# A change to a kernel

A Trainium2 kernel in raw Bass. Each change is traced through the code before it is run; then its result is given, and at the end why.

## The kernel

This version passes the check below. Parts that the changes do not touch are left out, as marked.

~~~python
import numpy as np
from contextlib import ExitStack, contextmanager
import concourse.bass as bass
from concourse import mybir
F32 = mybir.dt.float32
F16 = mybir.dt.float16
I32 = mybir.dt.int32
BF16 = mybir.dt.bfloat16
ALU = mybir.AluOpType
ACT = mybir.ActivationFunctionType
AX = mybir.AxisListType
P = 128
B, S, D = 32, 64, 256
# ... lines 14 to 16 left out
SUBS = 4
# ... lines 18 to 22 left out
        self.sem = core.sem(name)
        self.per = per
    def at(self, i, k):
        return i * self.per + (self.per + k)
# ... lines 27 to 55 left out
        self.ps = ctx.enter_context(nc.psum_tensor("ps", [P, 8, 512], F32))
# ... lines 57 to 59 left out
        self.ident = base.take([P, P], F32)
# ... lines 61 to 126 left out
def spread(ap, n):
    return ap.unsqueeze(len(ap.shape)).broadcast_to([*ap.shape, n])
# ... lines 129 to 133 left out
def credit(eng, *tallies):
    for t in tallies:
        eng.sem_inc(t.sem, t.per)
def product(nc, out, stationary, moving, start, stop, group=True):
    pairs = [(a, b) for x, a in enumerate(stationary) for y, b in enumerate(moving) if x + y < 2]
    for n, (a, b) in enumerate(pairs):
        last = nc.tensor.matmul(out, a, b, start=start and n == 0, stop=stop and n == len(pairs) - 1,
                                skip_group_check=not group)
    return last
ATTN_HEADS, ATTN_HD = 16, 128
# ... lines 144 to 167 left out
def attn_stage(core, w, jobs=(), first=0):
    nc, ps = core.nc, core.ps
    Q, K, V, SC, T, O, A = 0, 1, 2, 3, 4, 5, (6, 7)
    region = Region(core, AT_ATTN)
    sb = lambda shape, dt=F32: region.take(shape, dt)
    bias, bo = sb([P, 3, ATTN_HEADS]), sb([P, D])
# ... lines 174 to 179 left out
    top, total, inv = (sb([P, 2, SUBS]) for _ in range(3))
    shift, e = (sb([P, 2, SUBS, S]) for _ in range(2))
    prob = sb([P, 2, SUBS, P])
# ... lines 183 to 185 left out
    sem = lambda name: core.sem("attn_" + name)
# ... lines 187 to 191 left out
    tally = lambda name, per: Tally(core, "attn_" + name, per)
# ... lines 193 to 197 left out
    maxed, shifted, summed, inverse = (tally(c, ATTN_HEADS) for c in ("maxed", "shifted", "summed", "inverse"))
    exped = tally("exped", ATTN_HEADS)
    probs = tally("probs", 2 * ATTN_HEADS)
# ... lines 201 to 204 left out
    o_lo = tally("o_lo", ATTN_HEADS)
    projected = tally("projected", ATTN_HEADS)
    added = tally("added", SUBS)
    raw = w.raw(core)
    with nc.Block() as block:
# ... lines 210 to 304 left out
        def _(act):
# ... lines 306 to 311 left out
            def body(i, alive):
                for t in range(ATTN_HEADS):
# ... lines 314 to 332 left out
                    if alive(h):
# ... lines 334 to 336 left out
                        nc.scalar.activation(oT[0][:, h % 2, :], ps[:, O, :], ACT.Identity, bias=bias[:, 2, hh:hh + 1]).then_inc(o_hi.sem, 1)
            steps(act, body)
        @block.vector
        def _(dve):
# ... lines 341 to 348 left out
            for t in range(TILES + lag):
# ... lines 350 to 353 left out
                if t >= lag:
# ... lines 355 to 357 left out
                    nc.vector.tensor_tensor(x_all[1][part], ps[:, (Q, K, V, SC)[c % ATTN_RING], 0:D].rearrange("p (k q) -> p k q", q=P),
                                            x_all[0][part], ALU.subtract).then_inc(s_lo, 1)
            dve.wait_ge(s_lo, TILES)
            dve.wait_ge(s_small, ATTN_SMALL)
            def body(i, alive):
                for t in range(ATTN_HEADS):
# ... lines 364 to 370 left out
                    if alive(h):
                        dve.wait_ge(scored.sem, scored.at(i, h + 1))
                        nc.vector.tensor_reduce(top[:, h % 2, :], scores[:, h % 2], AX.X, ALU.max).then_inc(maxed.sem, 1)
                        dve.wait_ge(maxed.sem, maxed.at(i, h + 1))
                        dve.wait_ge(exped.sem, exped.at(i, h - 1))
                        nc.vector.tensor_tensor(shift[:, h % 2], scores[:, h % 2], spread(top[:, h % 2, :], S), ALU.subtract).then_inc(shifted.sem, 1)
                        dve.wait_ge(exped.sem, exped.at(i, h + 1))
                        dve.wait_ge(probs.sem, probs.at(i, 2 * h - 2))
                        nc.vector.tensor_reduce(total[:, h % 2, :], e[:, h % 2], AX.X, ALU.add).then_inc(summed.sem, 1)
                        dve.wait_ge(summed.sem, summed.at(i, h + 1))
                        nc.vector.reciprocal(inv[:, h % 2, :], total[:, h % 2, :]).then_inc(inverse.sem, 1)
                    if alive(t):
# ... lines 383 to 385 left out
                        nc.vector.tensor_scalar(kT[:, h % 2, :], ps[:, K, :], bias[:, 1, h:h + 1], None, ALU.add).then_inc(k_kept.sem, 1)
                    h = t - 3
                    if alive(h):
# ... lines 389 to 391 left out
                        nc.vector.scalar_tensor_tensor(out=oT[1][:, h % 2, :], in0=ps[:, O, :], scalar=bias[:, 2, hh:hh + 1], in1=oT[0][:, h % 2, :],
                                                       op0=ALU.add, op1=ALU.subtract).then_inc(o_lo.sem, 1)
                    if alive(t - 4) and t == 3:
                        dve.wait_ge(s_biased, TILES)
                        dve.wait_ge(projected.sem, projected.at(i, 0))
                        for s in range(SUBS):
                            xs = core.x[:, (i - 1) * SUBS + s, :]
                            nc.vector.tensor_tensor(xs, ps[:, A[s // 2], s % 2 * D:(s % 2 + 1) * D], xs, ALU.add).then_inc(added.sem, 1)
                        for s in range(SUBS):
                            dve.wait_ge(added.sem, added.before(i, s + 1))
# ... lines 402 to 404 left out
        def _(pool):
            credit(pool, probs)
            nc.gpsimd.memset(prob[:, :, :, :], 0.0).then_inc(s_cleared, 1)
            pool.wait_ge(s_cleared, 1)
            def make(j):
                src, sc, dst = raw[j]
# ... lines 411 to 414 left out
                nc.gpsimd.tensor_tensor(dst, a, b, ALU.mult).then_inc(s_made, 1)
# ... lines 416 to 420 left out
            for i in range(STEPS + 1):
                alive = (lambda k: k >= 0) if i == 0 else (lambda k: k < 0) if i == STEPS else (lambda k: True)
                for t in range(ATTN_HEADS):
                    h = t - 1
                    if done < len(raw):
                        if alive(h - 1):
                            pool.wait_ge(probs.sem, probs.at(i, 2 * h))
# ... lines 428 to 431 left out
                    if alive(h):
                        pool.wait_ge(inverse.sem, inverse.at(i, h + 1))
                        pool.wait_ge(turned.sem, turned.at(i, h - 1))
                        for b in range(2):
                            r = slice(b * S, (b + 1) * S)
                            nc.gpsimd.tensor_tensor(prob[r, h % 2, :, b * S:(b + 1) * S], e[r, h % 2], spread(inv[r, h % 2, :], S),
                                                    ALU.mult).then_inc(probs.sem, 1)
                    if i == 0:
                        if alive(h):
                            pool.wait_ge(probs.sem, probs.at(i, 2 * h + 2))
# ... lines 442 to 445 left out
                    if 1 <= i < STEPS and later < len(jobs):
                        pool.wait_ge(probs.sem, probs.at(i, 2 * h + 2))
# ... lines 448 to 450 left out
CROSS_HEADS, CROSS_KVH, CROSS_HD = 16, 4, 128
CROSS_REP = CROSS_HEADS // CROSS_KVH
CROSS_GW = CROSS_REP * CROSS_HD
CROSS_SCALE = 1.0 / float(np.sqrt(CROSS_HD))
CROSS_RMS_EPS = 1e-6
CROSS_UNITS = SUBS * CROSS_KVH
CROSS_TURNS = 2 + CROSS_KVH
CROSS_NORMS = 2 * CROSS_KVH + CROSS_HEADS
CROSS_KEYS = 2 * S
class CrossWeights:
    def __init__(self, region):
        self.q = [region.take([P, KD, CROSS_HEADS * CROSS_HD], F16) for p in range(2)]
        self.kv = [region.take([P, 4, KD, CROSS_KVH * CROSS_HD], F16) for p in range(2)]
# ... lines 464 to 474 left out
def cross_stage(core, w, jobs=(), first=0):
    nc, ps = core.nc, core.ps
    QP, KVP, TQ, SC, PT, O, ACC, LNB = range(8)
    tally = lambda name, per: Tally(core, "x_" + name, per)
    xn = tally("xn", SUBS)
    xn_turned = tally("xn_turned", SUBS)
    x_hi = tally("x_hi", SUBS)
    x_lo = tally("x_lo", SUBS)
    c_hi, c_lo = tally("c_hi", SUBS), tally("c_lo", SUBS)
    kv_ready, q_ready = tally("kv_ready", CROSS_UNITS), tally("q_ready", CROSS_UNITS)
    kv_kept, q_kept = tally("kv_kept", CROSS_UNITS), tally("q_kept", CROSS_UNITS)
    squared = tally("squared", SUBS * CROSS_TURNS)
    summed = tally("summed", SUBS * CROSS_TURNS)
# ... lines 488 to 497 stand in the diff
    mixed, o_hi, o_lo = tally("mixed", CROSS_UNITS), tally("o_hi", CROSS_UNITS), tally("o_lo", CROSS_UNITS)
    projected = tally("projected", CROSS_UNITS)
    added = tally("added", SUBS)
    s_ctx = [core.sem("x_ctx0"), core.sem("x_ctx1")]
# ... lines 502 to 504 left out
    with ExitStack() as own:
        def sb(name, shape, dt):
            return region.take(shape, dt)
# ... lines 508 to 510 left out
        root = sb("root", [P, 3, CROSS_NORMS], F32)
        qs = sb("qs", [P, 2, CROSS_KVH, CROSS_GW], F32)
        ks = sb("ks", [P, 2, CROSS_KVH * CROSS_HD], F32)
        cRaw = sb("cRaw", [P, 2, KD, P], F32)
        v = sb("v", [P, SUBS, 2, CROSS_KVH * CROSS_HD], F32)
        square = sb("square", [P, 2, CROSS_GW], F32)
        sums, rms = sb("sums", [P, 2, CROSS_NORMS], F32), sb("rms", [P, 2, CROSS_NORMS], F32)
# ... lines 518 to 532 stand in the diff
            return ([0, 1], [2], [3, 4], [5])[g]
        def unit(t, lag):
            k = t - lag
            return k, k // CROSS_KVH, k % CROSS_KVH
        @block.sync
        def _(sp):
            for n, name in enumerate(("cos", "sin", "L0_xattn_q_norm_w", "L0_xattn_k_norm_w")):
                sp.dma_start(raw[:, n, :], core.ins[name]).then_inc(s_const, 16)
            sp.dma_start(maskf[:, :], core.ins["mask"]).then_inc(s_const, 16)
            stage_weights(core, sp, jobs, first)
        @block.tensor
        def _(pe):
            credit(pe, xn_turned, kv_ready, q_ready, turned, scored, p_turned, mixed, projected)
            def body(i, alive):
                for t in range(CROSS_UNITS):
                    k, s, g = unit(t, L_TURN)
                    if alive(k) and g == 0:
                        pe.wait_ge(xn.sem, xn.at(i, s + 1))
                        pe.wait_ge(x_lo.sem, x_lo.at(i, s))
                        for c in range(KD):
                            last = nc.tensor.transpose(ps[:, LNB, c * P:(c + 1) * P], xnorm[:, s % 2, c * P:(c + 1) * P], core.ident[:, :])
                        last.then_inc(xn_turned.sem, 1)
                    k, s, g = unit(t, L_PROJ)
                    if alive(k):
                        src = cT if g % 2 == 0 else xT
                        if g == 0:
                            pe.wait_ge(c_lo.sem, c_lo.at(i, s + 1))
                            pe.wait_ge(x_lo.sem, x_lo.at(i, s + 1))
# ... lines 561 to 565 left out
                        pe.wait_ge(squared.sem, squared.at(i, CROSS_TURNS * s + min(g, 2) + g))
                        for c in range(KD):
                            last = product(nc, ps[:, QP, :], [q[:, s % 2, c, :] for q in xT], [q[:, c, g * CROSS_GW:(g + 1) * CROSS_GW] for q in w.q], c == 0, c == KD - 1)
                        last.then_inc(q_ready.sem, 1)
                    k, s, g = unit(t, L_SCORE)
# ... lines 571 to 578 stand in the diff
                                last = nc.tensor.matmul(ps[:, SC, c * CROSS_KEYS:(c + 1) * CROSS_KEYS], qT[:, k % 2, b, r * P:(r + 1) * P],
                                                        kT[:, s % 2, g, b, :], start=False, stop=True, skip_group_check=True)
                        last.then_inc(scored.sem, 1)
                    k, s, g = unit(t, L_MIX)
                    if alive(k):
                        pe.wait_ge(pT_kept.sem, pT_kept.at(i, k + 1))
                        pe.wait_ge(o_lo.sem, o_lo.at(i, k))
                        for b in range(2):
                            last = nc.tensor.matmul(ps[:, O, b * CROSS_REP * S:(b + 1) * CROSS_REP * S], v[:, s % SUBS, b, g * CROSS_HD:(g + 1) * CROSS_HD],
# ... lines 588 to 590 left out
                    if alive(k):
                        pe.wait_ge(probs.sem, probs.at(i, k + 1))
                        pe.wait_ge(pT_kept.sem, pT_kept.at(i, k))
                        for c in range(4):
                            last = nc.tensor.transpose(ps[:, PT, c * P:(c + 1) * P], prob[:, k % 2, c, :], core.ident[:, :])
                        last.then_inc(p_turned.sem, 1)
                    k, s, g = unit(t, L_FLIP)
# ... lines 598 to 604 stand in the diff
                            last.then_inc(turned.sem, 1)
                    k, s, g = unit(t, L_OUT)
                    if alive(k):
                        pe.wait_ge(o_lo.sem, o_lo.at(i, k + 1))
                        if g == 0:
                            pe.wait_ge(added.sem, added.at(i, s))
                        for r in range(CROSS_REP):
                            last = product(nc, ps[:, ACC, 0:D], [q[:, k % 2, r, :] for q in oT], [q[:, g * CROSS_REP + r, :] for q in w.out],
                                           g == 0 and r == 0, g == CROSS_KVH - 1 and r == CROSS_REP - 1)
                        last.then_inc(projected.sem, 1)
                    k, s, g = unit(t, L_FLIP)
# ... lines 616 to 622 stand in the diff
                            last.then_inc(turned.sem, 1)
            steps(pe, body)
        @block.scalar
        def _(act):
            credit(act, x_hi, kv_kept, q_kept, squared, turn_kept, exped, pT_kept, o_hi)
            def body(i, alive):
                for t in range(CROSS_UNITS):
                    k, s, g = unit(t, L_TURN)
                    if alive(k) and g == 0:
                        act.wait_ge(xn_turned.sem, xn_turned.at(i, s + 1))
                        act.wait_ge(q_ready.sem, q_ready.at(i, CROSS_KVH * (s - 1)))
                        nc.scalar.activation(xT[0][:, s % 2], ps[:, LNB, 0:D].rearrange("p (c q) -> p c q", c=KD), ACT.Copy).then_inc(x_hi.sem, 1)
                    k, s, g = unit(t, L_PROJ)
                    if alive(k):
                        act.wait_ge(kv_ready.sem, kv_ready.at(i, k + 1))
                        if g < 2:
                            n = CROSS_TURNS * s + 2 * g
                            act.wait_ge(roped.sem, roped.at(i, CROSS_TURNS * (s - 1) + g + 1))
                            nc.scalar.activation(ks[:, g, :], ps[:, KVP, :], ACT.Copy)
                            act.wait_ge(summed.sem, summed.at(i, n - 1))
                            nc.scalar.activation(square[:, n % 2, :], ps[:, KVP, :], ACT.Square, scale=CROSS_SCALE).then_inc(squared.sem, 1)
                            act.wait_ge(squared.sem, squared.at(i, n + 1))
                            act.sem_inc(kv_kept.sem, 1)
                        else:
                            half = g - 2
                            act.wait_ge(mixed.sem, mixed.at(i, CROSS_KVH * (s - 3)))
                            nc.scalar.activation(v[half * S:(half + 1) * S, s % SUBS, 0, :], ps[0:S, KVP, :], ACT.Copy)
                            nc.scalar.activation(v[half * S:(half + 1) * S, s % SUBS, 1, :], ps[S:P, KVP, :], ACT.Copy).then_inc(kv_kept.sem, 1)
                        act.wait_ge(q_ready.sem, q_ready.at(i, k + 1))
                        n = CROSS_TURNS * s + min(g + 1, 2) + g
                        act.wait_ge(roped.sem, roped.at(i, CROSS_TURNS * (s - 2) + g + 3))
                        nc.scalar.activation(qs[:, s % 2, g, :], ps[:, QP, :], ACT.Copy).then_inc(q_kept.sem, 1)
                        act.wait_ge(summed.sem, summed.at(i, n - 1))
# ... lines 656 to 664 stand in the diff
                        act.wait_ge(projected.sem, projected.at(i, k - 1))
                        nc.scalar.activation(oT[0][:, k % 2].rearrange("p r (b q) -> p b r q", b=2),
                                             ps[:, O, :].rearrange("p (b r q) -> p b r q", b=2, r=CROSS_REP), ACT.Copy).then_inc(o_hi.sem, 1)
                    k, s, g = unit(t, L_PTURN)
# ... lines 669 to 673 left out
                    if alive(k):
                        for u in turns_at(g):
                            n = CROSS_TURNS * s + u
                            act.wait_ge(turned.sem, turned.at(i, n + 1))
                            if u < 2:
                                act.wait_ge(scored.sem, scored.at(i, CROSS_KVH * (s - 1)))
                                nc.scalar.activation(kT[:, s % 2, :, :, u * S:(u + 1) * S],
                                                     ps[:, TQ, :].rearrange("p (g b m) -> p g b m", g=CROSS_KVH, b=2), ACT.Copy).then_inc(turn_kept.sem, 1)
                            else:
                                kq = CROSS_KVH * s + u - 2
                                act.wait_ge(scored.sem, scored.at(i, kq - 1))
                                nc.scalar.activation(qT[:, kq % 2].rearrange("p b (r q) -> p r b q", r=CROSS_REP),
                                                     ps[:, TQ, :].rearrange("p (r b q) -> p r b q", r=CROSS_REP, b=2), ACT.Copy).then_inc(turn_kept.sem, 1)
            steps(act, body)
# ... lines 688 to 694 stand in the diff
                for n in range(2):
                    nc.vector.tensor_tensor(table[:, n, 0, :], raw[:, 0, :], raw[:, 2 + n, :], ALU.mult)
# ... lines 697 to 703 stand in the diff
                for t in range(CROSS_UNITS):
                    k, s, g = unit(t, 0)
                    if alive(k) and g == 0:
                        dve.wait_ge(xn_turned.sem, xn_turned.at(i, s - 1))
                        normalise(core, dve, xnorm[:, s % 2, :], i * SUBS + s).then_inc(xn.sem, 1)
# ... lines 709 to 711 left out
                    if alive(k):
                        for u in turns_at(g):
                            n = CROSS_TURNS * s + u
# ... lines 715 to 717 left out
                            dve.wait_ge(joined.sem, joined.at(i, n - 1))
                            a4, b4, s4 = (q.rearrange("p (r d) -> p r d", d=CROSS_HD) for q in (ropeA[:, n % 4, :], ropeB[:, n % 2, :], src))
                            if u == 0:
                                last = nc.vector.tensor_tensor(a4, s4, raw[:, 3, :].unsqueeze(1).broadcast_to([P, CROSS_REP, CROSS_HD]), ALU.mult)
                            else:
                                nc.vector.tensor_tensor(a4, s4, tab[:, 0, :].unsqueeze(1).broadcast_to([P, CROSS_REP, CROSS_HD]), ALU.mult)
                                for a, b in ((0, half), (half, 0)):
                                    last = nc.vector.tensor_tensor(b4[:, :, a:a + half], s4[:, :, b:b + half],
                                                                   tab[:, 1, a:a + half].unsqueeze(1).broadcast_to([P, CROSS_REP, half]), ALU.mult)
                            last.then_inc(roped.sem, 1)
                    k, s, g = unit(t, L_SCORE)
                    if alive(k):
                        sc = ps[:, SC, :].rearrange("p (c m) -> p c m", c=4)
# ... lines 731 to 738 stand in the diff
                        nc.vector.tensor_tensor(xT[1][:, s % 2], ps[:, LNB, 0:D].rearrange("p (c q) -> p c q", c=KD),
                                                xT[0][:, s % 2], ALU.subtract).then_inc(x_lo.sem, 1)
                    k, s, g = unit(t, L_PROJ)
                    if alive(k):
                        for n, row in {0: [(0, 0), (1, 2)], 1: [(2, 1), (3, 3)], 2: [(4, 4)], 3: [(5, 5)]}[g]:
                            dve.wait_ge(squared.sem, squared.at(i, CROSS_TURNS * s + n + 1))
                            if n == 0:
                                dve.wait_ge(rooted.sem, rooted.at(i, RSQRT_STEPS * (s - 1)))
                            nc.vector.tensor_reduce(sums[:, s % 2, row * CROSS_KVH:(row + 1) * CROSS_KVH],
# ... lines 748 to 754 stand in the diff
                        dve.wait_ge(o_hi.sem, o_hi.at(i, k + 1))
                        nc.vector.tensor_tensor(oT[1][:, k % 2].rearrange("p r (b q) -> p b r q", b=2),
                                                ps[:, O, :].rearrange("p (b r q) -> p b r q", b=2, r=CROSS_REP),
                                                oT[0][:, k % 2].rearrange("p r (b q) -> p b r q", b=2), ALU.subtract).then_inc(o_lo.sem, 1)
                    k, s, g = unit(t, L_SCORE)
                    if alive(k):
                        dve.wait_ge(exped.sem, exped.at(i, k + 1))
                        dve.wait_ge(probs.sem, probs.at(i, k - 1))
                        nc.vector.tensor_reduce(total[:, k % 2, :], e[:, k % 2], AX.X, ALU.add).then_inc(totalled.sem, 1)
                        dve.wait_ge(totalled.sem, totalled.at(i, k + 1))
                        nc.vector.reciprocal(inv[:, k % 2, :], total[:, k % 2, :]).then_inc(inverse.sem, 1)
                    k, s, g = unit(t, L_OUT)
                    if alive(k) and g == CROSS_KVH - 1:
                        dve.wait_ge(projected.sem, projected.at(i, k + 1))
                        tile = core.x[:, i * SUBS + s, :]
                        nc.vector.tensor_tensor(tile, ps[:, ACC, 0:D], tile, ALU.add).then_inc(added.sem, 1)
                        dve.wait_ge(added.sem, added.at(i, s + 1))
                        measure(core, dve, i * SUBS + s)
# ... lines 773 to 779 stand in the diff
            load_context(0)
            load_context(1)
            for i in range(STEPS + 1):
                alive = (lambda k: k >= 0) if i == 0 else (lambda k: k < 0) if i == STEPS else (lambda k: True)
                for t in range(CROSS_UNITS):
                    k, s, g = unit(t, L_ROPE)
                    if alive(k):
                        if g == 0:
                            pool.wait_ge(rooted.sem, rooted.at(i, RSQRT_STEPS * (s + 1)))
                        for u in turns_at(g):
                            n = CROSS_TURNS * s + u
                            pool.wait_ge(roped.sem, roped.at(i, n + 1))
                            a = ropeA[:, n % 4, :]
                            if u > 0:
                                nc.gpsimd.tensor_tensor(a, a, ropeB[:, n % 2, :], ALU.add).then_inc(joined.sem, 1)
# ... lines 795 to 802 stand in the diff
                        pool.wait_ge(p_turned.sem, p_turned.at(i, k - 1))
                        nc.gpsimd.tensor_tensor(prob[:, k % 2], e[:, k % 2], spread(inv[:, k % 2, :], CROSS_KEYS), ALU.mult).then_inc(probs.sem, 1)
                    k, s, g = unit(t, 0)
                    if alive(k) and g == 0:
# ... lines 807 to 809 left out
                        pool.wait_ge(kv_ready.sem, kv_ready.at(i, CROSS_KVH * (s - 1)))
                        pool.sem_inc(core.passed, 1)
                        nc.gpsimd.tensor_copy(cT[0][:, s % 2], src).then_inc(c_hi.sem, 1)
                        pool.wait_ge(c_hi.sem, c_hi.at(i, s + 1))
                        nc.gpsimd.tensor_tensor(cT[1][:, s % 2], src, cT[0][:, s % 2], ALU.subtract).then_inc(c_lo.sem, 1)
                        if tile + 2 < TILES:
                            pool.wait_ge(c_lo.sem, c_lo.at(i, s + 1))
                            load_context(tile + 2)
                    if i < STEPS:
                        a, b = (len(jobs) * (i * CROSS_UNITS + t + c) // (STEPS * CROSS_UNITS) for c in (0, 1))
# ... lines 820 to 839 left out
def ffn_stage(core, w, jobs=(), first=0):
    nc, ps = core.nc, core.ps
    G, U, ACC, R = (0, 1), (2, 3), (4, 5), 6
    region = Region(core, AT_FFN)
    sb = lambda shape, dt=F32: region.take(shape, dt)
# ... lines 845 to 853 left out
    sem = lambda name: core.sem("ffn_" + name)
    s_settled, s_normed, s_turned, s_xhi, s_xlo = (sem(c) for c in ("stats", "normed", "turned", "xhi", "xlo"))
    s_gate, s_up, s_silu, s_h, s_mag = (sem(c) for c in ("gate", "up", "silu", "h", "mag"))
    s_beats, s_votes, s_kept, s_hi, s_lo, s_down, s_added = (sem(c) for c in ("beats", "votes", "kept", "hi", "lo", "down", "added"))
    BEATS, VOTES = 4, 7
    with nc.Block() as block:
# ... lines 860 to 863 left out
        def _(pool):
            def norm(j):
                pool.wait_ge(s_turned, KD * j)
                for s in range(SUBS):
                    tile = j * SUBS + s
                    nc.gpsimd.tensor_scalar(xnorm[:, s, :], core.x[:, tile, :], core.meanvar[:, tile, 0:1], core.rstd[:, tile, :],
                                            ALU.subtract, ALU.mult).then_inc(s_normed, 1)
            pool.wait_ge(s_settled, 1)
            norm(0)
            for e in range(FFN_UNITS + FFN_LAG):
# ... lines 874 to 876 left out
                if 0 <= k < FFN_UNITS:
                    pool.wait_ge(s_hi, k + 1)
                    nc.gpsimd.tensor_tensor(hT[1][:, k % FFN_MEMBERS], h[:, k // FFN_MEMBERS % 2, k % FFN_MEMBERS], hT[0][:, k % FFN_MEMBERS],
                                            ALU.subtract).then_inc(s_lo, 1)
# ... lines 881 to 884 left out
        def _(dve):
            settle(core, dve, "ffn")
            dve.drain().then_inc(s_settled, 1)
            def x_lo(j, c):
                dve.wait_ge(s_xhi, KD * j + c + 1)
                nc.vector.tensor_tensor(xT[1][:, j % 2, c], ps[:, R, :], xT[0][:, j % 2, c], ALU.subtract).then_inc(s_xlo, 1)
            def gated(k):
# ... lines 892 to 896 left out
                nc.vector.tensor_tensor(h[:, k // FFN_MEMBERS % 2, k % FFN_MEMBERS], ps[:, U[k % 2], :], silu[:, k % 2], ALU.mult).then_inc(s_h, 1)
# ... lines 898 to 912 left out
            def vote(g):
# ... lines 914 to 916 left out
                nc.vector.tensor_tensor(votes[:, 1], w0[:, 1], b0[:, 0], ALU.subtract).then_inc(s_votes, 1)
                nc.vector.tensor_tensor(votes[:, 2], b0[:, 1], w1[:, 0], ALU.subtract).then_inc(s_votes, 1)
                nc.vector.tensor_tensor(votes[:, 3], b0[:, 1], w1[:, 1], ALU.add).then_inc(s_votes, 1)
            def keep(g):
                dve.wait_ge(s_votes, VOTES * (g + 1))
                dve.wait_ge(s_mag, FFN_MEMBERS * (g + 1))
                for f, (least, op) in enumerate(((2.0, ALU.is_ge), (1.0, ALU.is_ge), (0.0, ALU.is_ge), (1.0, ALU.is_le))):
                    hv = h[:, g % 2, f]
                    nc.vector.scalar_tensor_tensor(out=hv, in0=votes[:, f], scalar=least, in1=hv, op0=op, op1=ALU.mult).then_inc(s_kept, 1)
# ... lines 926 to 1021 left out
CH_HEADS = CH_SETS * CH_RGS
# ... lines 1023 to 1026 left out
CH_SCALE = 0.5
# ... lines 1028 to 1040 left out
def channel_stage(core, keys):
    nc, ps = core.nc, core.ps
    A, T, O = (0, 2), (4, 5, 6), 7
    kp = keys.rows
    region = Region(core, (AT_CHANNEL_K[1], AT_CHANNEL[1]))
    sb = lambda shape, dt=F32: region.take(shape, dt)
# ... lines 1047 to 1055 left out
    oo, inv = sb([P, 2, D]), sb([P, 2, D])
    total, part = sb([P, 2, CH_HEADS * D // P]), sb([P, 2, CH_HEADS * D // P])
    od = nc.dram_tensor("ch_out", (TILES, CH_RGS, 2, 32, D), F32, kind="Internal").ap()
    rd = nc.dram_tensor("ch_inverse", (TILES, CH_HEADS, D), F32, kind="Internal").ap()
    sem = lambda name: core.sem("ch_" + name)
# ... lines 1061 to 1064 left out
    s_inverse, s_divided, s_finished = sem("inverse"), sem("divided"), sem("finished")
# ... lines 1066 to 1075 left out
    with nc.Block() as block:
# ... lines 1077 to 1209 left out
        def _(act):
            for b in range(CH_SLOTS + CH_HALF):
                for g in range(CH_RGS):
                    if b < CH_SLOTS:
# ... lines 1214 to 1217 left out
                        nc.scalar.activation(pT[:, b % 3, g], ps[:, T[n % len(T)], :].rearrange("p (u t) -> p u t", u=KD), ACT.Exp,
                                             scale=CH_SCALE).then_inc(s_exped, 1)
# ... lines 1220 to 1226 left out
        def _(dve):
            settle(core, dve, "ch")
            dve.drain().then_inc(s_ones, 1)
            def top(user, t, half_pair):
# ... lines 1231 to 1307 left out
ALIBI_HEADS, ALIBI_KVH, ALIBI_HD = 16, 4, 16
ALIBI_PAIRS = 2
ALIBI_UNITS = SUBS * ALIBI_PAIRS
# ... lines 1311 to 1324 left out
def alibi_stage(core, w, keys):
    nc, ps = core.nc, core.ps
    LNB, QB, KB_, VB, SC, PT, O, ACC = range(8)
    tally = lambda name, per: Tally(core, "al_" + name, per)
    normed, x_lo = tally("normed", SUBS), tally("x_lo", SUBS)
# ... lines 1330 to 1333 left out
    biased, maxed, shifted, totalled, inverse = (tally(c, ALIBI_UNITS) for c in ("biased", "maxed", "shifted", "totalled", "inverse"))
    exped, probs = tally("exped", ALIBI_UNITS), tally("probs", ALIBI_UNITS)
    p_turned, pT_kept = tally("p_turned", ALIBI_UNITS), tally("pT_kept", ALIBI_UNITS)
    mixed, o_hi, o_lo = tally("mixed", ALIBI_UNITS), tally("o_hi", ALIBI_UNITS), tally("o_lo", ALIBI_UNITS)
    projected, added = tally("projected", SUBS), tally("added", SUBS)
# ... lines 1339 to 1341 left out
    c_hi, c_lo, s_ones, k_in = (core.sem("al_" + c) for c in ("c_hi", "c_lo", "c_ones", "k_in"))
    L_TURN, L_PROJ, L_SCORE, L_PROB, L_PTURN, L_MIX, L_OUT = 1, 2, 4, 5, 7, 7, 8
    region = Region(core, AT_FFN)
    sb = lambda name, shape, dt: region.take(shape, dt)
# ... lines 1346 to 1350 left out
    bias = sb("bias", [P, ALIBI_KVH, S], F32)
    logits, e, prob = (sb(c, [P, 2, 8, S], F32) for c in ("logits", "e", "prob"))
    top, total, inv = (sb(c, [P, 2, 8], F32) for c in ("top", "total", "inv"))
# ... lines 1354 to 1360 left out
    with nc.Block() as block:
# ... lines 1362 to 1445 left out
        def _(act):
            credit(act, x_hi, q_kept, k_kept, v_kept, exped, pT_kept, o_hi)
            act.wait_ge(s_zero, 2)
            def body(i, alive):
                for t in range(ALIBI_UNITS):
# ... lines 1451 to 1461 left out
                    if alive(k) and a == 0:
# ... lines 1463 to 1473 left out
                        for j in range(8):
                            last = nc.scalar.activation(kT[:, s % 2, :, j, :], ps[:, KB_, 0:P].rearrange("p (b k) -> p b k", b=2), ACT.Copy,
                                                        scale=core.headmask[:, j:j + 1])
# ... lines 1477 to 1575 left out
def moe_stage(core, w):
    nc, ps = core.nc, core.ps
    G, U, CW, ACC, R = (0, 1), (2, 3), 4, (5, 6), 7
    tally = lambda name, per: Tally(core, "moe_" + name, per)
# ... lines 1580 to 1592 left out
    added = tally("added", SUBS)
    s_const, s_out, s_setup = core.sem("moe_const"), core.sem("out"), core.sem("moe_setup")
    region = Region(core, AT_MOE)
    sb = lambda shape, dt=F32: region.take(shape, dt)
# ... lines 1597 to 1629 left out
    with nc.Block() as block:
# ... lines 1631 to 1737 left out
        def _(dve):
# ... lines 1739 to 1741 left out
            def set_up():
# ... lines 1743 to 1745 left out
                nc.vector.tensor_tensor(router[1], router_raw, router[0], ALU.subtract).then_inc(s_setup, 1)
                nc.vector.tensor_scalar(unit_diag, core.ident, -1.0, 1.0, ALU.mult, ALU.add).then_inc(s_setup, 1)
                dve.wait_ge(s_setup, 4)
                nc.vector.tensor_tensor(simdiag, simdiag, unit_diag, ALU.mult).then_inc(s_setup, 1)
                dve.wait_ge(s_setup, 5)
                nc.vector.tensor_tensor(simdiag, simdiag, core.ident, ALU.add).then_inc(s_setup, 1)
# ... lines 1752 to 1797 left out
            def body(i, alive):
# ... lines 1799 to 1804 left out
                for t in range(MOE_UNITS):
# ... lines 1806 to 1810 left out
                    if alive(t) and t in (1, 2):
                        c = t - 1
                        dve.wait_ge(next_hi.sem, next_hi.at(i, c + 1))
                        nc.vector.tensor_tensor(nextT[1][:, c, :], ps[:, R, :], nextT[0][:, c, :], ALU.subtract).then_inc(next_lo.sem, 1)
# ... lines 1815 to 1837 left out
                    if alive(t) and t == 14:
                        dve.wait_ge(cw_hi.sem, cw_hi.at(i, 1))
                        nc.vector.tensor_tensor(cwn[MOE_EXPERTS:2 * MOE_EXPERTS, :], ps[0:MOE_EXPERTS, R, :], cwn[0:MOE_EXPERTS, :], ALU.subtract).then_inc(cw_lo.sem, 1)
# ... lines 1841 to 1847 left out
                    if alive(e):
# ... lines 1849 to 1852 left out
                        nc.vector.tensor_tensor(hv, ps[:, U[e % 2], :], silu[:, e % 2, :], ALU.mult).then_inc(gated.sem, 1)
                    e = unit(t, MOE_FRONT + 1)
                    if alive(e):
                        dve.wait_ge(h_hi.sem, h_hi.at(i, e + 1))
                        nc.vector.tensor_tensor(hT[1][:, e % 2, :], h[:, e % 2, :], hT[0][:, e % 2, :], ALU.subtract).then_inc(h_lo.sem, 1)
                    e = unit(t, MOE_FRONT)
                    if alive(e):
# ... lines 1860 to 1862 left out
                        nc.vector.tensor_tensor(hv, ps[:, CW, :], hv, ALU.mult).then_inc(weighed.sem, 1)
                    e = unit(t, MOE_FRONT + 2)
                    if alive(e) and e % MOE_UNITS == MOE_UNITS - 1:
                        dve.wait_ge(down.sem, down.at(i, e + 1))
                        for s in range(SUBS):
                            tile = core.x[:, (i - 1) * SUBS + s, :]
                            nc.vector.tensor_tensor(tile, ps[:, ACC[s // 2], s % 2 * D:(s % 2 + 1) * D], tile, ALU.add).then_inc(added.sem, 1)
# ... lines 1870 to 1873 left out
        core = Core(nc, ctx, ins, out)
# ... lines 1875 to 1894 left out
def constants():
    half = CROSS_HD // 2
    inv = (1.0 / 10000.0 ** (np.arange(0, CROSS_HD, 2, dtype=np.float32) / CROSS_HD)).astype(np.float32)
    angle = np.outer(np.arange(S, dtype=np.float32), inv).astype(np.float32)
    angle = np.concatenate([angle, angle], -1)
    sine = np.sin(angle)
# ... lines 1901 to 1907 stand in the diff
    alibi = np.where(future[:, None, :], np.float32(-1e30), slopes[None, :, None] * rel[:, None, :])
    row = np.arange(P)
    column = np.arange(MOE_EXPERTS * MOE_FF) // MOE_FF
    select = (row[:, None] % MOE_EXPERTS == column[None]) & (row[:, None] < 2 * MOE_EXPERTS)
    f32 = lambda a: np.ascontiguousarray(a, dtype=np.float32)
    return {
        "ident": np.eye(P, dtype=np.float32),
        "headmask": f32(row[:, None] // ALIBI_HD == np.arange(8)[None]),
        "cos": f32(np.tile(np.cos(angle), (2, 1))),
        "sin": f32(np.tile(sine, (2, 1))),
        "mask": f32(mask),
        "alibi": f32(alibi),
        "iota": f32(np.tile(np.arange(MOE_EXPERTS), (P, 1))),
        "select": np.ascontiguousarray(select.reshape(P, MOE_UNITS, P), dtype=np.float16),
    }
def kernel(**inputs):
    import concourse.bacc as bacc
    from concourse.bass_utils import run_bass_kernel_spmd
    a = {name: np.asarray(value) for name, value in inputs.items()}
# ... lines 1927 to 1953 left out
~~~

## The check

Each version is built for the chip and then run in the instruction-level simulator with its race detector on. The run must end, and the outputs must be finite and agree with the reference within bounds. A version can fail by a data race, a semaphore race, a deadlock, NaN or inf, wrong values, a read of memory that it has not written, or a refusal by the build. The simulator fills memory that was never written with NaN and refuses most reads of bytes that still belong to an earlier tile.

## Change 1, to the kernel above

~~~diff
--- before.py
+++ after.py
@@ -488,10 +488,11 @@
     rooted = tally("rooted", SUBS * RSQRT_STEPS)
     roped = tally("roped", SUBS * CROSS_TURNS)
     joined = tally("joined", SUBS * CROSS_TURNS)
-    scaled = tally("scaled", SUBS * CROSS_TURNS)
+    scaled = tally("scaled", SUBS * 2)
+    scales_set = tally("scales_set", SUBS * 4)
     turned, turn_kept = tally("turned", SUBS * CROSS_TURNS), tally("turn_kept", SUBS * CROSS_TURNS)
     scored = tally("scored", CROSS_UNITS)
-    maxed, shifted, totalled, inverse = (tally(c, CROSS_UNITS) for c in ("maxed", "shifted", "totalled", "inverse"))
+    maxed, negated, totalled, inverse = (tally(c, CROSS_UNITS) for c in ("maxed", "negated", "totalled", "inverse"))
     exped = tally("exped", CROSS_UNITS)
     probs = tally("probs", CROSS_UNITS)
     p_turned, pT_kept = tally("p_turned", CROSS_UNITS), tally("pT_kept", CROSS_UNITS)
@@ -518,15 +519,15 @@
         ropeA, ropeB = sb("ropeA", [P, 4, CROSS_GW], F32), sb("ropeB", [P, 2, CROSS_GW], F32)
         kT = sb("kT", [P, 2, CROSS_KVH, 2, CROSS_KEYS], F32)
         qT = sb("qT", [P, 2, 2, CROSS_REP * S], F32)
-        top, total, inv = (sb(c, [P, 2, 4], F32) for c in ("top", "total", "inv"))
-        shift, prob = (sb(c, [P, 2, 4, CROSS_KEYS], F32) for c in ("shift", "prob"))
-        e = shift
+        top, negtop, total, inv = (sb(c, [P, 2, 4], F32) for c in ("top", "negtop", "total", "inv"))
+        qscale = sb("qscale", [P, 2, CROSS_KVH, 2, 2], F32)
+        e, prob = (sb(c, [P, 2, 4, CROSS_KEYS], F32) for c in ("e", "prob"))
         pT = sb("pT", [P, 2, 2, CROSS_REP * S], F32)
         oT = [sb(f"oT{p}", [P, 2, CROSS_REP, P], F16) for p in range(2)]
         raw = sb("raw", [P, 4, CROSS_HD], F32)
         table = sb("table", [P, 2, 2, CROSS_HD], F32)
-        mask = sb("mask", [P, 4, CROSS_KEYS], BF16)
-        maskf = sb("maskf", [P, CROSS_KEYS], F32)
+        mask = sb("mask", [P, 4, S], BF16)
+        maskf = sb("maskf", [P, S], F32)
         ident = sb("ident", [P, P], BF16)
         block = own.enter_context(nc.Block())
         def turns_at(g):
@@ -571,8 +572,8 @@
                     if alive(k):
                         pe.wait_ge(s_tables, 1)
                         pe.wait_ge(turn_kept.sem, turn_kept.at(i, CROSS_TURNS * s + g + 3))
-                        pe.wait_ge(shifted.sem, shifted.at(i, k))
-                        nc.tensor.matmul(ps[:, SC, :], ident[:, :], mask[:, :, :].rearrange("p a b -> p (a b)"), start=True, stop=False, skip_group_check=True)
+                        pe.wait_ge(exped.sem, exped.at(i, k))
+                        nc.tensor.matmul(ps[:, SC, :].rearrange("p (c m) -> p c m", c=4)[:, :, S:CROSS_KEYS], ident[:, :], mask[:, :, :], start=True, stop=False, skip_group_check=True)
                         for b in range(2):
                             for r in range(2):
                                 c = b * 2 + r
@@ -598,7 +599,10 @@
                     if alive(k):
                         for u in turns_at(g)[0:1]:
                             n = CROSS_TURNS * s + u
-                            pe.wait_ge(scaled.sem, scaled.at(i, n + 1))
+                            if u < 2:
+                                pe.wait_ge(scaled.sem, scaled.at(i, 2 * s + u + 1))
+                            else:
+                                pe.wait_ge(joined.sem, joined.at(i, n + 1))
                             pe.wait_ge(turn_kept.sem, turn_kept.at(i, n))
                             for r in range(CROSS_REP):
                                 last = nc.tensor.transpose(ps[:, TQ, r * P:(r + 1) * P], ropeA[:, n % 4, r * CROSS_HD:(r + 1) * CROSS_HD], core.ident[:, :])
@@ -616,7 +620,10 @@
                     if alive(k):
                         for u in turns_at(g)[1:2]:
                             n = CROSS_TURNS * s + u
-                            pe.wait_ge(scaled.sem, scaled.at(i, n + 1))
+                            if u < 2:
+                                pe.wait_ge(scaled.sem, scaled.at(i, 2 * s + u + 1))
+                            else:
+                                pe.wait_ge(joined.sem, joined.at(i, n + 1))
                             pe.wait_ge(turn_kept.sem, turn_kept.at(i, n))
                             for r in range(CROSS_REP):
                                 last = nc.tensor.transpose(ps[:, TQ, r * P:(r + 1) * P], ropeA[:, n % 4, r * CROSS_HD:(r + 1) * CROSS_HD], core.ident[:, :])
@@ -656,9 +663,12 @@
                         nc.scalar.activation(square[:, n % 2, :], ps[:, QP, :], ACT.Square, scale=CROSS_SCALE).then_inc(squared.sem, 1)
                     k, s, g = unit(t, L_SCORE)
                     if alive(k):
-                        act.wait_ge(shifted.sem, shifted.at(i, k + 1))
+                        act.wait_ge(negated.sem, negated.at(i, k + 1))
                         act.wait_ge(probs.sem, probs.at(i, k - 1))
-                        nc.scalar.activation(e[:, k % 2], shift[:, k % 2], ACT.Exp, scale=CROSS_SCALE).then_inc(exped.sem, 1)
+                        for c in range(4):
+                            last = nc.scalar.activation(e[:, k % 2, c, :], ps[:, SC, c * CROSS_KEYS:(c + 1) * CROSS_KEYS], ACT.Exp,
+                                                        bias=negtop[:, k % 2, c:c + 1], scale=qscale[:, s % 2, g].rearrange("p b r -> p (b r)")[:, c:c + 1])
+                        last.then_inc(exped.sem, 1)
                     k, s, g = unit(t, L_MIX)
                     if alive(k):
                         act.wait_ge(mixed.sem, mixed.at(i, k + 1))
@@ -688,7 +698,7 @@
         @block.vector
         def _(dve):
             settle(core, dve, "x")
-            credit(dve, xn, x_lo, summed, rooted, roped, maxed, shifted, totalled, inverse, o_lo, added)
+            credit(dve, xn, x_lo, summed, rooted, roped, maxed, negated, totalled, inverse, o_lo, added)
             half = CROSS_HD // 2
             def make_tables():
                 dve.wait_ge(s_const, 80)
@@ -697,7 +707,7 @@
                     for a, b in ((0, half), (half, 0)):
                         nc.vector.tensor_tensor(table[:, n, 1, a:a + half], raw[:, 1, a:a + half], raw[:, 2 + n, b:b + half], ALU.mult)
                 nc.vector.tensor_copy(ident[:, :], core.ident[:, :])
-                nc.vector.tensor_copy(mask[:, :, :], maskf[:, :].unsqueeze(1).broadcast_to([P, 4, CROSS_KEYS]))
+                nc.vector.tensor_copy(mask[:, :, :], maskf[:, :].unsqueeze(1).broadcast_to([P, 4, S]))
                 dve.drain().then_inc(s_tables, 1)
                 dve.wait_ge(s_tables, 1)
             def body(i, alive):
@@ -731,8 +741,9 @@
                         dve.wait_ge(scored.sem, scored.at(i, k + 1))
                         nc.vector.tensor_reduce(top[:, k % 2, :], sc, AX.X, ALU.max).then_inc(maxed.sem, 1)
                         dve.wait_ge(maxed.sem, maxed.at(i, k + 1))
-                        dve.wait_ge(probs.sem, probs.at(i, k - 1))
-                        nc.vector.tensor_tensor(shift[:, k % 2], sc, spread(top[:, k % 2, :], CROSS_KEYS), ALU.subtract).then_inc(shifted.sem, 1)
+                        dve.wait_ge(scales_set.sem, scales_set.at(i, 4 * (s + 1)))
+                        nc.vector.scalar_tensor_tensor(out=negtop[:, k % 2, :], in0=top[:, k % 2, :], scalar=-1.0, in1=qscale[:, s % 2, g].rearrange("p b r -> p (b r)"),
+                                                       op0=ALU.mult, op1=ALU.mult).then_inc(negated.sem, 1)
                     k, s, g = unit(t, 1)
                     if alive(k) and g == 0:
                         dve.wait_ge(x_hi.sem, x_hi.at(i, s + 1))
@@ -748,7 +759,8 @@
                                                     square[:, n % 2, :].rearrange("p (r d) -> p r d", d=CROSS_HD), AX.X, ALU.add).then_inc(summed.sem, 1)
                         if g == CROSS_KVH - 1:
                             dve.wait_ge(summed.sem, summed.at(i, CROSS_TURNS * (s + 1)))
-                            dve.wait_ge(scaled.sem, scaled.at(i, CROSS_TURNS * (s - 1)))
+                            dve.wait_ge(scaled.sem, scaled.at(i, 2 * (s - 1)))
+                            dve.wait_ge(scales_set.sem, scales_set.at(i, 4 * (s - 1)))
                             rsqrt(core, dve, rooted, i, RSQRT_STEPS * s, sums[:, s % 2, :], CROSS_RMS_EPS, rms[:, s % 2, :], root)
                     k, s, g = unit(t, L_MIX)
                     if alive(k):
@@ -773,7 +785,7 @@
             steps(dve, body)
         @block.gpsimd
         def _(pool):
-            credit(pool, c_hi, c_lo, joined, scaled, probs)
+            credit(pool, c_hi, c_lo, joined, scaled, scales_set, probs)
             ctx = core.ins["ctxT"].rearrange("(k p) n -> p k n", p=P)
             def load_context(tile):
                 pool.dma_start(cRaw[:, tile % 2], ctx[:, :, tile * P:(tile + 1) * P]).then_inc(s_ctx[tile % 2], 16)
@@ -795,8 +807,18 @@
                                 pool.wait_ge(joined.sem, joined.at(i, n + 1))
                             else:
                                 pool.sem_inc(joined.sem, 1)
-                            a4 = a.rearrange("p (r d) -> p r d", d=CROSS_HD)
-                            nc.gpsimd.tensor_tensor(a4, a4, spread(rms[:, s % 2, u * CROSS_KVH:(u + 1) * CROSS_KVH], CROSS_HD), ALU.mult).then_inc(scaled.sem, 1)
+                            if u < 2:
+                                a4 = a.rearrange("p (r d) -> p r d", d=CROSS_HD)
+                                nc.gpsimd.tensor_tensor(a4, a4, spread(rms[:, s % 2, u * CROSS_KVH:(u + 1) * CROSS_KVH], CROSS_HD), ALU.mult).then_inc(scaled.sem, 1)
+                        if g == 0:
+                            pool.wait_ge(exped.sem, exped.at(i, CROSS_KVH * (s - 1)))
+                            heads = rms[:, s % 2, 2 * CROSS_KVH:CROSS_NORMS].rearrange("p (g r h) -> p g r h", r=2, h=2)
+                            pool.wait_ge(scaled.sem, scaled.at(i, 2 * (s + 1)))
+                            for b in range(2):
+                                for r in range(2):
+                                    nc.gpsimd.tensor_scalar(qscale[r * S:(r + 1) * S, s % 2, :, b, :], heads[b * S:(b + 1) * S, :, :, r], CROSS_SCALE, None,
+                                                            ALU.mult).then_inc(scales_set.sem, 1)
+                                    pool.wait_ge(scales_set.sem, scales_set.at(i, 4 * s + 2 * b + r + 1))
                     k, s, g = unit(t, L_PROB)
                     if alive(k):
                         pool.wait_ge(inverse.sem, inverse.at(i, k + 1))
@@ -1901,7 +1923,7 @@
     sine[:, :half] *= -1
     query, key = np.arange(P) % S, np.arange(S)
     future = key[None, :] > query[:, None]
-    mask = np.concatenate([np.zeros((P, S)), np.where(future, -1e9, 0.0)], 1)
+    mask = np.where(future, -1e30, 0.0)
     start = 2.0 ** (-2.0 ** (-(np.log2(ALIBI_HEADS) - 3)))
     slopes = np.array([start * start ** n for n in range(ALIBI_KVH)], np.float32)
     rel = (key[None, :] - query[:, None]).astype(np.float32)
~~~

### Trace

1. Hunks in order.
- Tallies: `scaled` gets per 8, new `scales_set` per 16, `shifted` becomes `negated`.
- Buffers: new `negtop` [P,2,4] and `qscale` [P,2,4,2,2]; `e` is its own buffer and `shift` goes; `mask` and `maskf` narrow to S columns.
- PE score: waits `exped.at(i,k)`; the mask matmul writes only columns S:128 of each chunk of bank SC.
- PE flips, two hunks: u<2 waits `scaled`, otherwise `joined`.
- ACT: four Exps read bank SC with `bias=negtop` and `scale=qscale`.
- DVE credit list; mask copy narrowed.
- DVE score: `negtop = -top*qscale`; the `probs` wait goes.
- DVE rsqrt: waits on `scaled` and `scales_set`.
- Pool credit list; rms scaling only for u<2; four `tensor_scalar` writes of `qscale` at g==0.
- Host mask is [P,S] with -1e30.

2. Counting. `at(i,k) = i*per + per + k`, and `credit` adds `per`, so `at(i,k)` means k increments into step i. `turns_at` gives u=0,1 at g=0, so `scaled` gains 2 per sub and 8 per step. `scales_set` gains 4 per sub and 16 per step. Both match their `per`. Pool credits `scales_set`, DVE credits `negated`. At i=0, s=0 PE waits `scaled` 9 and 10. At s=3 it waits 15 and 16. Pool waits `scales_set` 17, 18, 19, 20 at s=0 and 29 to 32 at s=3.

3. Does the narrowed mask matmul leave stale scores in bank SC? The Trainium skill, "PSUM — Partial Sum Buffer", states that a first matmul clears the written-bits of the whole bank on the quadrants it writes, and that a strided output sets bits only on its own columns. `ident` spans 128 partitions, so all four quadrants clear. Columns 64:128, 192:256, 320:384 and 448:512 are set. The score matmuls with `start=False` overwrite the context columns and add onto the mask in the others, as the old zeros did. Output and moving operand are both [128,4,64]. -1e30 fits bf16, and -1e30 times `qscale` stays finite, so Exp gives 0. The line declaring the `mask` input shape is left out.

4. Bank SC across three engines. PE increments `scored`. DVE waits `scored.at(i,k+1)`, reduces, waits `maxed`, writes `negtop` and increments `negated`. ACT waits `negated.at(i,k+1)`, so its reads follow DVE's. PE for unit k waits `exped.at(i,k)`, which is unit k-1's last Exp: 16 at k=0, met by the credit, then 17, and 31 at k=15. The increment sits on the fourth Exp only. The same page calls the ScalarE queue strict FIFO, and the first three Exps only read the bank ahead of it. No two engines share the bank at once.

5. `negtop` slot k%2: can DVE overwrite it while Exp k-2 reads it? DVE waited `scored.at(i,k+1)`, and that PE group waited `exped.at(i,k)`. Exps k-1 and k-2 are therefore done. `top` slot k%2 was read by the `negtop` op of k-2, whose `negated` increment precedes Exp k-2 on the same chain. The operands `top` and `qscale` are both SBUF, [P,4], and start at partition 0.

6. `e` after the split. ACT keeps `act.wait_ge(probs.sem, probs.at(i, k - 1))`, which covers Pool's read of e[k-2]. That Pool op follows `inverse` of k-2, which follows DVE's sum over e[k-2]. The dropped DVE `probs` wait guarded the write of `shift`, which is gone.

7. `qscale` writer and readers. Pool writes slot s%2 after `exped.at(i, 4*(s-1))`. For s=2 that is 4 Exps, units 0 to 3, the readers of slot 0; their `negtop` ops precede those Exps. DVE waits `scales_set.at(i, 4*(s+1))` before its read, and ACT follows through `negated`. The writes over b, r in 0..1 cover both partition halves, both b and all g, so every byte is written. Is there a cycle? Pool at rope of sub s needs Exps up to unit 4s-5. Those need `scales_set` of sub s-2, issued earlier by Pool, and `probs` up to unit 4s-7. Pool has issued that one if L_PROB minus L_ROPE is under 7. The lags are left out. With `alive(k)` true for negative k, s=-1 gives `at(i,0)` for the DVE wait, consistent with step i-1's total.

8. Layout of `qscale`. ACT writes `qT` as "p r b q" from bank TQ, so chunk c=b*2+r has rows `qT[:, k%2, b, r*128:(r+1)*128]`: head 2r on partitions 0:64, head 2r+1 on 64:128. `heads` is `(g r h)`, so head = 2r+h. The write takes `heads[b*64:(b+1)*64, :, :, r]` with the loop's r as h, into partition half h, slot b, free axis (g, r). Row h*64+q of chunk (b,r) gets rms of token b*64+q, head 2r+h. The flattening "(b r)" matches c. Query norms sit in rms rows 2 to 5, columns 8:24, row 2+g, as the `sums` rows show. The scale is positive, so the max commutes with it. The rope is linear, so scaling after it agrees.

9. Partition moves on Pool. For (b,r) = (0,1) the input starts at partition 0 and the output at 64; for (1,0) the reverse. The Trainium skill, "GPSIMD Engine Reference", says each core works on its own 16 partitions for ordinary compute and warns that consecutive Pool instructions are not ordered across cores. The second point is met: `rms` comes from DVE behind `rooted.at(i, RSQRT_STEPS*(s+1))`, and each write is followed by a `scales_set` wait. The start-partition refusal in "VectorE: DVE Perf Modes" compares SBUF inputs of two-input ops; this op has one input and an immediate. On an input and output with different start partitions on GpSimd, the Trainium skill does not say. Both starts are quadrant boundaries and both operands are SBUF. This point stays open.

10. `ropeA` and `rms`. For u≥2 the last write is the Pool add, and PE waits `joined.at(i,n+1)` for it. For u=0 the bare `sem_inc(joined)` comes after the previous turn's `joined` wait, so values rise one at a time; PE uses `scaled` there. The DVE wait before rewriting `ropeA` slot n%4 is left out. The rsqrt into `rms[s%2]` waits `scaled.at(i,2(s-1))` and `scales_set.at(i,4(s-1))`, all Pool reads of sub s-2. Space: `negtop` adds 32 B and `qscale` 128 B; the masks shed 768 B.

11. Weighing. No printed line gives a certain fault. The riskiest new access is ACT reading bank SC, closed by `act.wait_ge(negated.sem, negated.at(i, k + 1))` before it and `pe.wait_ge(exped.sem, exped.at(i, k))` after it. The open risks, in order, are a refusal of the partition-shifted Pool writes and a cycle through the unprinted lags. The forecast is a pass.

Verdict before the run: it passes the check (chance of passing: 70 in 100).

### Result

The version passed the check. It also gave the right result on a Trainium2 chip.

## Why change 1 passed

A near version failed with a data race:

~~~text
RaceCondition: Serialization hazard (Pool instruction with Q7 core 4 writing SBUF partitions 64-79 then Pool instruction with Q7 core 0 writing SBUF partitions 64-79): the earlier instruction is Pool instruction #249 and engine Pool is only synchronized with Pool instructions through #248 when the current instruction issues; two Q7 cores both reading, or both writing, the same 16 SBUF partitions at the same time can corrupt data and hang the Pool engine (seen on trn2 hardware). Make the Pool engine wait for the earlier instruction's completion before it issues the current one.
Earlier instruction:
[cut]
~~~

From that version to this one:

~~~diff
--- before.py
+++ after.py
@@ -814,8 +814,10 @@
                             pool.wait_ge(exped.sem, exped.at(i, CROSS_KVH * (s - 1)))
                             heads = rms[:, s % 2, 2 * CROSS_KVH:CROSS_NORMS].rearrange("p (g r h) -> p g r h", r=2, h=2)
+                            pool.wait_ge(scaled.sem, scaled.at(i, 2 * (s + 1)))
                             for b in range(2):
                                 for r in range(2):
                                     nc.gpsimd.tensor_scalar(qscale[r * S:(r + 1) * S, s % 2, :, b, :], heads[b * S:(b + 1) * S, :, :, r], CROSS_SCALE, None,
                                                             ALU.mult).then_inc(scales_set.sem, 1)
+                                    pool.wait_ge(scales_set.sem, scales_set.at(i, 4 * s + 2 * b + r + 1))
                     k, s, g = unit(t, L_PROB)
                     if alive(k):
~~~

The fragile place is the new Pool block that fills `qscale`. Its `tensor_scalar` for b=1, r=0 and for b=0, r=1 reads `heads` from one partition half and writes the other, right after other Pool instructions on the same partitions.

The message states the deciding rule: two Q7 cores both reading, or both writing, the same 16 partitions at once can corrupt data and hang Pool, so Pool must wait for the earlier instruction to complete. The Trainium skill, "GPSIMD Engine Reference", warns only of a read after another core's write.

Core 0 writing 64-79 fits the b=0, r=1 write. Without the waits, #249 on core 4 is likely the u=1 rms scaling of `a4`, which spans all 128 partitions and is the last instruction before the block; the message does not name the pair.

Two lines close this. `pool.wait_ge(scaled.sem, scaled.at(i, 2 * (s + 1)))` (10 at i=0, s=0) completes that scaling first. `pool.wait_ge(scales_set.sem, scales_set.at(i, 4 * s + 2 * b + r + 1))` (17 to 20) runs the four writes one at a time. Either wait alone is not run.

The trace in hindsight. The cause was reached only in part. Step 9 cited the `scales_set` wait after each write, but only for the order of consecutive Pool instructions across cores in general. It never named the `scaled` wait ahead of the block, nor the hazard of two cores writing the same partitions. Step 11 ranked ACT's read of bank SC as riskiest, while the near version broke in the Pool block. The pass and the right chip result settle step 9's doubt on partition-shifted Pool writes and step 7's doubt on a cycle. Steps 3, 7 and 10 rested on left-out lines: the `mask` input shape, the lags and the `ropeA` wait.

To carry over. When a change adds a GpSimd instruction whose input and output start on different partitions, check that Pool waits for the completion of the Pool instruction before it, and for its own completion before the next, even where the tensors differ.
